# Per-slot work order on the Vector, Scalar and GpSimd queues around the hidden-layer pipeline, with a new schedule for the top-k rounds and warm-up counts

A Trainium2 kernel in raw Bass, reviewed for correctness before it was run.

## The reference

~~~python
import numpy as np
import jax
import jax.numpy as jnp
def _softmax(x, axis=-1):
    return jax.nn.softmax(x, axis=axis)
def _gelu(x):
    return jax.nn.gelu(x, approximate=True)
def _silu(x):
    return jax.nn.silu(x)
def _sigmoid(x):
    return jax.nn.sigmoid(x)
def _layernorm(x, axis=-1, eps=1e-05):
    m = jnp.mean(x, axis=axis, keepdims=True)
    v = jnp.var(x, axis=axis, keepdims=True)
    return (x - m) / jnp.sqrt(v + eps)
def _scatter_add(tgt, idx, src, axis=0):
    return tgt.at[idx].add(src)
def _segment_sum(src, seg, n):
    return jax.ops.segment_sum(src, seg, n)
kernel_name = 'mk_flamingo_gated_d1_seqx_r8_5c7a4e'
def setup_inputs(seed: int=0):
    np.random.seed(seed)
    _w = jnp.asarray
    def _rec_inputs():
        import jax
        import jax.numpy as jnp
        _rk = jax.random.key(seed)
        x = 0.5 + 0.2887 * jax.random.normal(jax.random.fold_in(_rk, 1), (4, 256, 256), jnp.float32)
        _lenS = 256 - jax.random.randint(jax.random.fold_in(_rk, 7), (4,), 0, max(1, 256 // 4) + 1, jnp.int32)
        _lenS2 = 256 - jax.random.randint(jax.random.fold_in(_rk, 8), (4,), 0, max(1, 256 // 4) + 1, jnp.int32)
        _ctx_512P = jax.random.normal(jax.random.fold_in(_rk, 11), (4, 16, 64), jnp.float32)
        _ctx_512c = jax.random.dirichlet(jax.random.fold_in(_rk, 511), 0.3 * jnp.ones((16,), jnp.float32), (4, 256))
        _ctx_512t = jnp.einsum('bsk,bkd->bsd', _ctx_512c, _ctx_512P)
        _ctx_512t = _ctx_512t * jax.lax.rsqrt(jnp.mean(jnp.square(_ctx_512t)) + 1e-12) * 0.953939
        ctx_512 = -0.000392918 + 0.999932 * (_ctx_512t + 0.3 * jax.random.normal(jax.random.fold_in(_rk, 611), (4, 256, 64), jnp.float32))
        _g = jax.random.normal(jax.random.fold_in(_rk, 9001), (2, 1), jnp.float32)
        _g = jnp.sign(_g) * jnp.maximum(jnp.abs(_g), 1.0) + (_g == 0) * 1.0
        g_xattn = _g[0]
        g_ffn = _g[1]
        return (x, ctx_512, g_xattn, g_ffn)
    x, ctx_512, g_xattn, g_ffn = _rec_inputs()
    def _L0_xattn_setup():
        import jax, jax.numpy as jnp
        import numpy as np
        B, N, D = (16, 256, 64)
        H = 4
        TOP_K_RATIO = 0.3
        key = jax.random.key(seed)
        k1, k2, k3, k4 = jax.random.split(key, 4)
        h = jax.random.normal(k1, (B, N, D), dtype=jnp.float32)
        adj_raw = jax.random.uniform(k2, (B, N, N), dtype=jnp.float32)
        lim = 1.0 / np.sqrt(D)
        Wq = jax.random.uniform(k3, (D, D), minval=-lim, maxval=lim, dtype=jnp.float32)
        Wk = jax.random.uniform(k4, (D, D), minval=-lim, maxval=lim, dtype=jnp.float32)
        gamma_raw = jnp.float32(-0.85)
        return {'h': h, 'adj_raw': adj_raw, 'Wq': Wq, 'Wk': Wk, 'gamma_raw': gamma_raw}
    _L0_xattn_all = _L0_xattn_setup()
    _L0_xattn_in = {k: v for k, v in _L0_xattn_all.items() if k in ('Wq', 'Wk', 'gamma_raw')}
    del _L0_xattn_all
    def _L0_ffn_setup():
        import jax, jax.numpy as jnp
        import numpy as np
        B, S, H = (2, 128, 256)
        E, K = (8, 2)
        I = 176
        IS = 704
        WSCALE = 0.02
        key = jax.random.key(seed)
        ks = jax.random.split(key, 9)
        f32 = jnp.float32
        return {'hidden_states': jax.random.normal(ks[0], (B, S, H), dtype=f32), 'gate_w': jax.random.normal(ks[1], (E, H), dtype=f32) * WSCALE, 'w_gate': jax.random.normal(ks[2], (E, H, I), dtype=f32) * WSCALE, 'w_up': jax.random.normal(ks[3], (E, H, I), dtype=f32) * WSCALE, 'w_down': jax.random.normal(ks[4], (E, I, H), dtype=f32) * WSCALE, 'sw_gate': jax.random.normal(ks[5], (H, IS), dtype=f32) * WSCALE, 'sw_up': jax.random.normal(ks[6], (H, IS), dtype=f32) * WSCALE, 'sw_down': jax.random.normal(ks[7], (IS, H), dtype=f32) * WSCALE, 'shared_gate_w': jax.random.normal(ks[8], (H, 1), dtype=f32) * WSCALE}
    _L0_ffn_all = _L0_ffn_setup()
    _L0_ffn_in = {k: v for k, v in _L0_ffn_all.items() if k in ('gate_w', 'w_gate', 'w_up', 'w_down', 'sw_gate', 'sw_up', 'sw_down', 'shared_gate_w')}
    del _L0_ffn_all
    return {'x': x, 'ctx_512': ctx_512, 'g_xattn': g_xattn, 'g_ffn': g_ffn, 'L0_xattn_Wq': _L0_xattn_in['Wq'], 'L0_xattn_Wk': _L0_xattn_in['Wk'], 'L0_xattn_gamma_raw': _L0_xattn_in['gamma_raw'], 'L0_ffn_gate_w': _L0_ffn_in['gate_w'], 'L0_ffn_w_gate': _L0_ffn_in['w_gate'], 'L0_ffn_w_up': _L0_ffn_in['w_up'], 'L0_ffn_w_down': _L0_ffn_in['w_down'], 'L0_ffn_sw_gate': _L0_ffn_in['sw_gate'], 'L0_ffn_sw_up': _L0_ffn_in['sw_up'], 'L0_ffn_sw_down': _L0_ffn_in['sw_down'], 'L0_ffn_shared_gate_w': _L0_ffn_in['shared_gate_w']}
def reference(x, ctx_512, g_xattn, g_ffn, L0_xattn_Wq, L0_xattn_Wk, L0_xattn_gamma_raw, L0_ffn_gate_w, L0_ffn_w_gate, L0_ffn_w_up, L0_ffn_w_down, L0_ffn_sw_gate, L0_ffn_sw_up, L0_ffn_sw_down, L0_ffn_shared_gate_w):
    import jax
    import jax.numpy as jnp
    def _L0_xattn_ref(h, adj_raw, Wq, Wk, gamma_raw):
        import jax, jax.numpy as jnp
        import numpy as np
        B, N, D = (16, 256, 64)
        H = 4
        TOP_K_RATIO = 0.3
        b, n, dm = h.shape
        d = dm // H
        Q = (h @ Wq.T).reshape(b, n, H, d).transpose(0, 2, 1, 3)
        K = (h @ Wk.T).reshape(b, n, H, d).transpose(0, 2, 1, 3)
        sim = jnp.einsum('bhnd,bhmd->bnm', Q, K) / (jnp.sqrt(jnp.float32(d)) * H)
        k = max(1, int(n * TOP_K_RATIO))
        topk_vals = jax.lax.top_k(sim, k)[0]
        threshold = topk_vals[:, :, -1:]
        sparse_mask = (sim >= threshold).astype(sim.dtype)
        A_learned = jax.nn.sigmoid(sim) * sparse_mask
        A_learned = (A_learned + jnp.swapaxes(A_learned, -1, -2)) * 0.5
        gamma = jax.nn.sigmoid(gamma_raw)
        return (1.0 - gamma) * adj_raw + gamma * A_learned
    def _L0_ffn_ref(hidden_states, gate_w, w_gate, w_up, w_down, sw_gate, sw_up, sw_down, shared_gate_w):
        import jax, jax.numpy as jnp
        import numpy as np
        B, S, H = (2, 128, 256)
        E, K = (8, 2)
        I = 176
        IS = 704
        WSCALE = 0.02
        x = hidden_states
        logits = jnp.einsum('bsh,eh->bse', x, gate_w)
        probs = jax.nn.softmax(logits, axis=-1)
        top_w, top_i = jax.lax.top_k(probs, K)
        top_w = top_w / jnp.sum(top_w, axis=-1, keepdims=True)
        onehot = jax.nn.one_hot(top_i, E, dtype=x.dtype)
        combine = jnp.einsum('bsk,bske->bse', top_w, onehot)
        g = jnp.einsum('bsh,ehi->besi', x, w_gate)
        u = jnp.einsum('bsh,ehi->besi', x, w_up)
        h = jax.nn.silu(g) * u
        expert_out = jnp.einsum('besi,eih->besh', h, w_down)
        moe_out = jnp.einsum('besh,bse->bsh', expert_out, combine)
        sh = jax.nn.silu(x @ sw_gate) * (x @ sw_up)
        shared_out = sh @ sw_down
        shared_gate = jax.nn.sigmoid(x @ shared_gate_w)
        return moe_out + shared_out * shared_gate
    x = x + jnp.tanh(g_xattn[0]) * _L0_xattn_ref(ctx_512, _layernorm(x, axis=-1), L0_xattn_Wq, L0_xattn_Wk, L0_xattn_gamma_raw)
    x = x + jnp.tanh(g_ffn[0]) * _L0_ffn_ref(_layernorm(x, axis=-1), L0_ffn_gate_w, L0_ffn_w_gate, L0_ffn_w_up, L0_ffn_w_down, L0_ffn_sw_gate, L0_ffn_sw_up, L0_ffn_sw_down, L0_ffn_shared_gate_w)
    return x
_drawn_inputs = setup_inputs
def setup_inputs(seed=0):
    import zlib
    import numpy as np
    out = dict(_drawn_inputs(seed))
    spreads = {}
    factors = {'L0_ffn_gate_w': 6.78,
     'L0_ffn_w_gate': 5.976,
     'L0_ffn_w_up': 5.918,
     'L0_ffn_w_down': 5.914,
     'L0_ffn_sw_gate': 4.158,
     'L0_ffn_sw_up': 4.136,
     'L0_ffn_sw_down': 4.135,
     'L0_ffn_shared_gate_w': 8.0}
    for name, (base, spread) in spreads.items():
        noise = np.random.default_rng([zlib.crc32(name.encode()), seed]).standard_normal(out[name].shape)
        drawn = base * np.exp(spread * noise) if base else spread * noise
        out[name] = jnp.asarray(drawn.astype(out[name].dtype))
    for name, factor in factors.items():
        out[name] = (out[name] * factor).astype(out[name].dtype)
    return out
~~~

## The kernel before

This version passed the check below.

~~~python
from contextlib import ExitStack
import concourse.bass as bass
from concourse import mybir
ALU = mybir.AluOpType
ACT = mybir.ActivationFunctionType
F32 = mybir.dt.float32
F32R = mybir.dt.float32r
U32 = mybir.dt.uint32
P = 128
NB, NTOK, D, DC = 4, 256, 256, 64
KD = D // P
E, EI, SI = 8, 176, 704
MOE_CH = E * EI // P
CHUNKS = (E * EI + SI) // P
TAIL = E * EI + SI - CHUNKS * P
PAIRS = CHUNKS // 2
SLOTS = PAIRS + 1
TOPK = int(NTOK * 0.3)
ROUNDS = (TOPK + 7) // 8
EPS = 1e-5
CW = 10
CB_WRITES = (MOE_CH + 1) // 2
BIG = 3.0e38
assert 2 * PAIRS == CHUNKS and TAIL == 64 and NTOK == 2 * P
PIECE = 1024
PIECES = []
for _q in range(CHUNKS // 4):
    PIECES += [("gu", 4 * _q), ("gu", 4 * _q + 2), ("wd", 4 * _q)]
PIECES += [("tail", CHUNKS)]
C_IOTA, C_HALF, C_SCAL, C_GW = P, P + 8, P + 9, P + 12
CONST = C_GW + KD * CW
WCOLS = PIECE * (len(PIECES) - 1) + 512
RING = 5
EARLY = 7
WARM_LOAD, WARM_COPY, WARM_TOPK, WARM_Y = 7, 2, 16, 4
def gu_at(chunk):
    n = PIECES.index(("tail", CHUNKS) if chunk == CHUNKS else ("gu", chunk - chunk % 2))
    return n, n * PIECE + (0 if chunk == CHUNKS else 512 * (chunk % 2))
def wd_at(chunk):
    n = PIECES.index(("tail", CHUNKS) if chunk == CHUNKS else ("wd", chunk - chunk % 4))
    return n, n * PIECE + (256 if chunk == CHUNKS else 256 * (chunk % 4))
def build(nc, x, qk_in, sel, const, wpack, out):
    x_v = x.rearrange("b (r p) d -> p (b r) d", p=P)
    out_v = out.rearrange("b (r p) d -> p (b r) d", p=P)
    NSLOT = NB * SLOTS
    with ExitStack() as ctx:
        def sb(name, shape, dt=F32):
            return ctx.enter_context(nc.sbuf_tensor(name, shape, dt))
        def sem(name):
            return ctx.enter_context(nc.semaphore(name))
        def bank(name):
            return ctx.enter_context(nc.psum_tensor(name, [P, 512], F32))
        gate_ps = [bank("gate0"), bank("gate1")]
        up_ps = [bank("up0"), bank("up1")]
        cb_ps = bank("cb")
        down_ps = [bank("down0"), bank("down1")]
        misc_ps = bank("misc")
        xs = sb("xs", [P, 2 * NB, D])
        qk_sb = sb("qk_sb", [DC, 2 * DC + NB * NTOK])
        w_qk = qk_sb[:, 0:2 * DC]
        ctxT = qk_sb[:, 2 * DC:]
        qT = sb("qT", [DC, NB * NTOK])
        kT = sb("kT", [DC, NB * NTOK])
        const_sb = sb("const_sb", [P, CONST])
        ident = const_sb[:, 0:P]
        iota8 = const_sb[:, C_IOTA:C_IOTA + 8]
        minus_half = const_sb[:, C_HALF:C_HALF + 1]
        scal_sb = const_sb[:, C_SCAL:C_SCAL + 3]
        gw_raw = const_sb[:, C_GW:C_GW + KD * CW]
        idle = sb("idle", [P, 512], mybir.dt.bfloat16)
        tscal = sb("tscal", [P, 3])
        coef = sb("coef", [P, 4])
        c_res, c_adj, c_ffn = coef[:, 1:2], coef[:, 2:3], tscal[:, 1:2]
        gw_hi = sb("gw_hi", [P, KD * CW], F32R)
        gw_lo = sb("gw_lo", [P, KD * CW], F32R)
        sel_raw = sb("sel_raw", [2 * CW, MOE_CH * P])
        sel_r = sb("sel_r", [2 * CW, MOE_CH * P], F32R)
        shared_w = sb("shared_w", [P, NB, 2])
        raw = sb("raw", [P, RING, PIECE])
        w_hi = sb("w_hi", [P, WCOLS], F32R)
        w_lo = sb("w_lo", [P, WCOLS], F32R)
        sim = sb("sim", [P, 2, NTOK])
        work = sb("work", [P, 2, NTOK])
        top8 = sb("top8", [P, 2, 8])
        th1 = sb("th1", [P, 2, NTOK])
        adj = sb("adj", [P, 2, NTOK])
        st1 = sb("st1", [P, 2, 6])
        mv1 = sb("mv1", [P, NB, 2, 2])
        ln1 = sb("ln1", [P, NB, 4, 2])
        st2 = sb("st2", [P, 2, 6])
        mv2 = sb("mv2", [P, 2, 2])
        rs2 = sb("rs2", [P, 2, 2])
        y = sb("y", [P, 2, D])
        yT_hi = sb("yT_hi", [P, NB, 2 * NTOK], F32R)
        yT_lo = sb("yT_lo", [P, NB, 2 * NTOK], F32R)
        lg = sb("lg", [P, 2, CW])
        lmax = sb("lmax", [P, 2, 8])
        lidx = sb("lidx", [P, 2, 8], U32)
        lidf = sb("lidf", [P, 2, 8])
        dz = sb("dz", [P, 2, 2])
        tdz = sb("tdz", [P, 2, 2])
        wts = sb("wts", [P, 2, 3])
        pick = sb("pick", [P, 2, 8])
        comb = sb("comb", [P, 2, CW])
        comb_split = sb("comb_split", [P, 2, 2 * CW])
        cT = sb("cT", [2 * CW, NB * NTOK], F32R)
        act_in = sb("act_in", [P, 1])
        act_out = sb("act_out", [P, 1])
        silu_sb = sb("silu_sb", [P, 2, 512])
        h32 = sb("h32", [P, 2, 512])
        h_hi = sb("h_hi", [P, 3, 512], F32R)
        h_lo = sb("h_lo", [P, 3, 512], F32R)
        comb_hi = sb("comb_hi", [P, 2, CW], F32R)
        qk0_in, ctx_in, sel_in, const_in = (sem(n) for n in ("qk0_in", "ctx_in", "sel_in", "const_in"))
        x_in = [sem(f"x_in{b}") for b in range(NB)]
        raw_in = [sem(f"raw_in{s}") for s in range(RING)]
        out_sent = sem("out_sent")
        qk_ready, sim_ready, adjT_ready, yT_ready, logit_ready, cT_ready = (sem(n) for n in (
            "qk_ready", "sim_ready", "adjT_ready", "yT_ready", "logit_ready", "cT_ready"))
        gu_ready, cb_ready, down_done = sem("gu_ready"), sem("cb_ready"), sem("down_done")
        tscal_done, q_copied, sim_copied, tanh_done, th1_done, base_done, sel_done = (sem(n) for n in (
            "tscal_done", "q_copied", "sim_copied", "tanh_done", "th1_done", "base_done", "sel_done"))
        yhi_done, tdz_done, cT_copied, silu_done, hhi_done, whi_done = (sem(n) for n in (
            "yhi_done", "tdz_done", "cT_copied", "silu_done", "hhi_done", "whi_done"))
        zeroed, xstat_step, mv1_done, topk_step, adj_done, x2a_done, x2_done = (sem(n) for n in (
            "zeroed", "xstat_step", "mv1_done", "topk_step", "adj_done", "x2a_done", "x2_done"))
        stat2_step, mv2_done, y_done, ylo_done, route_step, dz_done, comb_done = (sem(n) for n in (
            "stat2_step", "mv2_done", "y_done", "ylo_done", "route_step", "dz_done", "comb_done"))
        t2_done, hid_done, moe_added, out_done, k_copied, shared_done = (sem(n) for n in (
            "t2_done", "hid_done", "moe_added", "out_done", "k_copied", "shared_done"))
        gw_split, coef_step, ln1_step, ln1_done = (sem(n) for n in (
            "gw_split", "coef_step", "ln1_step", "ln1_done"))
        rs2_step, rs2_done, wlo_done, hlo_done = (sem(n) for n in (
            "rs2_step", "rs2_done", "wlo_done", "hlo_done"))
        def sim_bank(b, r):
            if b == 0 and r == 1:
                return down_ps[1][:, 0:NTOK]
            return (down_ps[1] if b == 1 else misc_ps)[:, r * NTOK:(r + 1) * NTOK]
        def qk_bank(b):
            return (up_ps[1], gate_ps[0], gate_ps[1], up_ps[0])[b]
        def hidden_made(eng, s):
            if s % SLOTS < CB_WRITES:
                eng.wait_ge(hid_done, s // SLOTS * CB_WRITES + s % SLOTS + 1)
            else:
                eng.wait_ge(t2_done, s + 1)
        block = ctx.enter_context(nc.Block())
        @block.sync
        def _(sp):
            first = 2 * DC + NTOK
            sp.dma_start(qk_sb[:, 0:first], qk_in[:, 0:first]).then_inc(qk0_in, 16)
            sp.dma_start(xs[:, 0:2, :], x_v[:, 0:2, :]).then_inc(x_in[0], 16)
            for n in range(len(PIECES)):
                if n >= RING:
                    sp.wait_ge(wlo_done, n - RING + 1)
                w = min(PIECE, WCOLS - n * PIECE)
                sp.dma_start(raw[:, n % RING, 0:w], wpack[:, n * PIECE:n * PIECE + w]).then_inc(raw_in[n % RING], 16)
                if n == 0:
                    sp.dma_start(qk_sb[:, first:], qk_in[:, first:]).then_inc(ctx_in, 16)
                if 1 <= n < NB:
                    b = n
                    sp.dma_start(xs[:, 2 * b:2 * b + 2, :], x_v[:, 2 * b:2 * b + 2, :]).then_inc(x_in[b], 16)
            for i in range(2 * NB):
                sp.wait_ge(out_done, i + 1)
                sp.dma_start(out_v[:, i, :], xs[:, i, :]).then_inc(out_sent, 16)
            sp.wait_ge(out_sent, 16 * 2 * NB)
        @block.tensor
        def _(pe):
            def query_key(b, ps):
                pe.matmul(ps[:, 0:NTOK], w_qk, ctxT[:, b * NTOK:(b + 1) * NTOK],
                          start=True, stop=True).then_inc(qk_ready, 1)
            def similarity(b):
                pe.wait_ge(q_copied, b + 1)
                pe.wait_ge(k_copied, b + 1)
                for r in range(2):
                    i = 2 * b + r
                    pe.matmul(sim_bank(b, r), qT[:, i * P:(i + 1) * P], kT[:, b * NTOK:(b + 1) * NTOK],
                              start=True, stop=True).then_inc(sim_ready, 1)
            def transpose_adj(b):
                pe.wait_ge(adj_done, 2 * (b + 1))
                for r in range(2):
                    for c in range(2):
                        last = pe.transpose(misc_ps[:, r * NTOK + c * P:r * NTOK + (c + 1) * P],
                                            adj[:, c, r * P:(r + 1) * P], ident)
                last.then_inc(adjT_ready, 1)
            def transpose_y(b):
                pe.wait_ge(y_done, 2 * (b + 1))
                for k in range(KD):
                    for r in range(2):
                        last = pe.transpose(misc_ps[:, k * NTOK + r * P:k * NTOK + (r + 1) * P],
                                            y[:, r, k * P:(k + 1) * P], ident)
                last.then_inc(yT_ready, 1)
            def logits(b):
                pe.wait_ge(yhi_done, b + 1)
                pe.wait_ge(ylo_done, b + 1)
                pe.wait_ge(gw_split, 2)
                for r in range(2):
                    for k in range(KD):
                        at = slice(k * NTOK + r * P, k * NTOK + (r + 1) * P)
                        gk = slice(k * CW, (k + 1) * CW)
                        for n, (a, w) in enumerate(((yT_hi, gw_hi), (yT_hi, gw_lo), (yT_lo, gw_hi))):
                            last = pe.matmul(misc_ps[:, r * CW:(r + 1) * CW], a[:, b, at], w[:, gk],
                                             start=(k == 0 and n == 0), stop=(k == KD - 1 and n == 2))
                last.then_inc(logit_ready, 1)
            def transpose_comb(b):
                pe.wait_ge(comb_done, b + 1)
                for r in range(2):
                    last = pe.transpose(misc_ps[0:2 * CW, r * P:(r + 1) * P], comb_split[:, r, :], ident)
                last.then_inc(cT_ready, 1)
            def gate_up(s, between=None):
                g, m = s // SLOTS, s % SLOTS
                if m == 0:
                    pe.wait_ge(yhi_done, g + 1)
                if s >= 2:
                    pe.wait_ge(silu_done, s - 1)
                    pe.wait_ge(t2_done, s - 1)
                chunks = (2 * m, 2 * m + 1) if m < PAIRS else (CHUNKS,)
                for q, c in enumerate(chunks):
                    n, col = gu_at(c)
                    if g == 0:
                        pe.wait_ge(whi_done, n + 1)
                        pe.wait_ge(wlo_done, n + 1)
                    for half, dst in enumerate((gate_ps, up_ps) if m < PAIRS else (gate_ps,)):
                        passes = [(w, yT_hi, k) for k in range(KD) for w in (w_hi, w_lo)]
                        passes += [(w_hi, yT_lo, k) for k in range(KD)]
                        for t, (w, a, k) in enumerate(passes):
                            wk = slice(col + (half * KD + k) * P, col + (half * KD + k + 1) * P)
                            if m == 0 and q == 0 and half == 0 and t == 2 * KD:
                                pe.wait_ge(ylo_done, g + 1)
                            last = pe.matmul(dst[s % 2][:, q * NTOK:(q + 1) * NTOK], w[:, wk],
                                             a[:, g, k * NTOK:(k + 1) * NTOK],
                                             start=(t == 0), stop=(t == len(passes) - 1))
                    if q == 0 and between is not None:
                        between()
                last.then_inc(gu_ready, 1)
            def spread_c(s):
                g, m = s // SLOTS, s % SLOTS
                if m >= CB_WRITES:
                    return
                if m == 0:
                    pe.wait_ge(cT_copied, g + 1)
                    pe.wait_ge(sel_done, 1)
                if s >= 1:
                    pe.wait_ge(hid_done, g * CB_WRITES + m)
                for j in range(2 * m, min(2 * m + 2, MOE_CH)):
                    q = j % 2
                    last = pe.matmul(cb_ps[:, q * NTOK:(q + 1) * NTOK], sel_r[:, j * P:(j + 1) * P],
                                     cT[:, g * NTOK:(g + 1) * NTOK], start=True, stop=True)
                last.then_inc(cb_ready, 1)
            def down(s, between=None):
                g, m = s // SLOTS, s % SLOTS
                pe.wait_ge(hhi_done, s + 1)
                pe.wait_ge(hlo_done, s + 1)
                if m == 0 and g >= 1:
                    pe.wait_ge(moe_added, g)
                if m == MOE_CH // 2 and g >= 1:
                    pe.wait_ge(out_done, 2 * g)
                if s == MOE_CH // 2:
                    pe.wait_ge(sim_copied, 4)
                chunks = (2 * m, 2 * m + 1) if m < PAIRS else (CHUNKS,)
                for q, c in enumerate(chunks):
                    n, col = wd_at(c)
                    if g == 0:
                        pe.wait_ge(whi_done, n + 1)
                        pe.wait_ge(wlo_done, n + 1)
                    rows = slice(0, P) if c < CHUNKS else slice(P - TAIL, P)
                    wc = slice(col, col + D)
                    for r in range(2):
                        at = slice(q * NTOK + r * P, q * NTOK + (r + 1) * P)
                        for t, (h, w) in enumerate(((h_hi, w_hi), (h_hi, w_lo), (h_lo, w_hi))):
                            last = pe.matmul(down_ps[c >= MOE_CH][:, r * D:(r + 1) * D], h[rows, s % 3, at], w[rows, wc],
                                             start=(c in (0, MOE_CH) and r == 0 and t == 0),
                                             stop=(c in (MOE_CH - 1, CHUNKS) and t == 2),
                                             skip_group_check=True)
                    if q == 0 and between is not None:
                        between()
                last.then_inc(down_done, 1)
            def keep_warm(n):
                for _ in range(n):
                    pe.matmul(cb_ps[:, :], idle[:, 0:P], idle[:, :], start=True, stop=True)
            pe.wait_ge(zeroed, 1)
            keep_warm(WARM_LOAD)
            pe.wait_ge(qk0_in, 16)
            query_key(0, qk_bank(0))
            keep_warm(WARM_COPY)
            similarity(0)
            pe.wait_ge(topk_step, 4 * (ROUNDS - 4))
            keep_warm(WARM_TOPK)
            pe.wait_ge(const_in, 16)
            transpose_adj(0)
            pe.wait_ge(ctx_in, 16)
            for b in range(1, NB):
                query_key(b, qk_bank(b))
            similarity(1)
            keep_warm(WARM_Y)
            pe.wait_ge(x2_done, 1)
            transpose_y(0)
            pe.wait_ge(q_copied, NB)
            pe.wait_ge(k_copied, NB)
            gate_up(0, between=lambda: logits(0))
            gate_up(1, between=lambda: transpose_comb(0))
            spread_c(0)
            for s in range(2, NSLOT):
                g, m = s // SLOTS, s % SLOTS
                gate_up(s)
                if m == 5 and g + 1 < NB:
                    pe.wait_ge(cT_copied, g + 1)
                    transpose_adj(g + 1)
                if m == 6 and g + 2 < NB:
                    pe.wait_ge(x2_done, g + 2)
                    similarity(g + 2)
                if m == 7 and g + 1 < NB:
                    if g + 2 < NB:
                        pe.wait_ge(sim_copied, 2 * (g + 3))
                    transpose_y(g + 1)
                if m == 8 and g + 1 < NB:
                    logits(g + 1)
                if s == 2:
                    spread_c(1)
                down(s - 2, between=(lambda: transpose_comb(g)) if m == 0 else None)
                spread_c(s)
            down(NSLOT - 2)
            down(NSLOT - 1)
        @block.scalar
        def _(act):
            def weights_hi(n):
                w = min(PIECE, WCOLS - n * PIECE)
                act.wait_ge(raw_in[n % RING], 16 * (n // RING + 1))
                act.activation(w_hi[:, n * PIECE:n * PIECE + w], raw[:, n % RING, 0:w], ACT.Copy).then_inc(whi_done, 1)
            def copy_q(b):
                act.wait_ge(qk_ready, b + 1)
                act.activation(qT[:, b * NTOK:(b + 1) * NTOK], qk_bank(b)[0:DC, 0:NTOK], ACT.Copy).then_inc(q_copied, 1)
            def copy_k(b):
                act.activation(kT[:, b * NTOK:(b + 1) * NTOK], qk_bank(b)[DC:2 * DC, 0:NTOK], ACT.Copy).then_inc(k_copied, 1)
            def copy_sim(b):
                if b >= 1:
                    act.wait_ge(adj_done, 2 * b)
                for r in range(2):
                    act.wait_ge(sim_ready, 2 * b + (r + 1 if b == 0 else 2))
                    act.activation(sim[:, r, :], sim_bank(b, r), ACT.Copy).then_inc(sim_copied, 1)
            def tanh_sim(b):
                act.wait_ge(sim_copied, 2 * b + 2)
                act.activation(th1[:, :, :], sim[:, :, :], ACT.Tanh, scale=1.0 / 32).then_inc(tanh_done, 1)
                act.wait_ge(tanh_done, b + 1)
                act.activation(th1[:, :, :], th1[:, :, :], ACT.Copy, bias=1.0).then_inc(th1_done, 1)
            def residual_base(b):
                act.wait_ge(ln1_done, b + 1)
                for r in range(2):
                    act.activation(xs[:, 2 * b + r, :], xs[:, 2 * b + r, :], ACT.Identity,
                                   bias=ln1[:, b, 3, r:r + 1], scale=ln1[:, b, 2, r:r + 1]).then_inc(base_done, 1)
            def split_y(b):
                act.wait_ge(yT_ready, b + 1)
                act.activation(yT_hi[:, b, :], misc_ps[:, :], ACT.Copy).then_inc(yhi_done, 1)
            def silu(s):
                act.wait_ge(gu_ready, s + 1)
                if s >= 2:
                    act.wait_ge(t2_done, s - 1)
                if s % SLOTS < PAIRS:
                    act.activation(silu_sb[:, s % 2, :], gate_ps[s % 2][:, :], ACT.Silu).then_inc(silu_done, 1)
                else:
                    act.activation(silu_sb[P - TAIL:P, s % 2, 0:NTOK], gate_ps[s % 2][0:TAIL, 0:NTOK],
                                   ACT.Silu).then_inc(silu_done, 1)
            def hidden_hi(s):
                hidden_made(act, s)
                if s >= 3:
                    act.wait_ge(down_done, s - 2)
                rows, cols = (slice(0, P), 512) if s % SLOTS < PAIRS else (slice(P - TAIL, P), NTOK)
                act.activation(h_hi[rows, s % 3, 0:cols], h32[rows, s % 2, 0:cols], ACT.Copy).then_inc(hhi_done, 1)
            act.wait_ge(zeroed, 2)
            act.activation(act_out[:, :], act_in[:, :], ACT.Silu)
            copy_q(0)
            copy_sim(0)
            tanh_sim(0)
            act.wait_ge(const_in, 16)
            act.activation(tscal[:, 0:2], scal_sb[:, 0:2], ACT.Tanh).then_inc(tscal_done, 1)
            act.activation(tscal[:, 2:3], scal_sb[:, 2:3], ACT.Tanh, scale=0.5).then_inc(tscal_done, 1)
            for n in range(EARLY):
                weights_hi(n)
                if n == 2:
                    residual_base(0)
                if n == 4:
                    act.wait_ge(sel_in, 16)
                    act.activation(sel_r[:, :], sel_raw[:, :], ACT.Copy).then_inc(sel_done, 1)
            for b in range(1, NB):
                copy_q(b)
                copy_k(b)
            copy_sim(1)
            split_y(0)
            tanh_sim(1)
            residual_base(1)
            for s in range(NSLOT):
                g, m = s // SLOTS, s % SLOTS
                if m == 0:
                    act.wait_ge(dz_done, g + 1)
                    act.activation(tdz[:, :, :], dz[:, :, :], ACT.Tanh, scale=0.5).then_inc(tdz_done, 1)
                silu(s)
                if s == (0 if g >= 1 else 1) + g * SLOTS:
                    act.wait_ge(cT_ready, g + 1)
                    act.activation(cT[:, g * NTOK:(g + 1) * NTOK], misc_ps[0:2 * CW, 0:NTOK], ACT.Copy).then_inc(cT_copied, 1)
                if g == 0 and EARLY + m < len(PIECES):
                    weights_hi(EARLY + m)
                if m == 3 and g >= 1 and g + 1 < NB:
                    residual_base(g + 1)
                if m == 6 and g + 2 < NB:
                    copy_sim(g + 2)
                    tanh_sim(g + 2)
                if m == 7 and g + 1 < NB:
                    split_y(g + 1)
                for late in {0: (), 1: (0,), 2: (1, 2)}.get(s, (s,)):
                    hidden_hi(late)
        @block.vector
        def _(dve):
            def stats(tile, st, mv, step, done, count):
                for r in range(2):
                    dve.bn_stats(st[:, r, :], tile[:, r, :]).then_inc(step, 1)
                for r in range(2):
                    dve.wait_ge(step, 2 * count + r + 1)
                    dve.bn_aggr(mv[:, r, :], st[:, r, :]).then_inc(done, 1)
            def x_stats(b):
                dve.wait_ge(x_in[b], 16)
                if b >= 1:
                    dve.wait_ge(mv1_done, 2 * b)
                stats(xs[:, 2 * b:2 * b + 2, :], st1, mv1[:, b, :, :], xstat_step, mv1_done, b)
            def topk_rounds(b, first, end):
                def follow(n):
                    if n >= 2:
                        dve.wait_ge(topk_step, n - 1)
                for k in range(first, end):
                    n = b * (4 * ROUNDS - 2) + 4 * k
                    for r in range(2):
                        if k == 0:
                            dve.wait_ge(sim_copied, 2 * b + r + 1)
                        follow(n + r)
                        dve.max(top8[:, r, :], (sim if k == 0 else work)[:, r, :]).then_inc(topk_step, 1)
                    if k < ROUNDS - 1:
                        for r in range(2):
                            follow(n + 2 + r)
                            dve.match_replace(work[:, r, :], top8[:, r, :], (sim if k == 0 else work)[:, r, :],
                                              -BIG).then_inc(topk_step, 1)
            def adjacency(b):
                kth = TOPK - 8 * (ROUNDS - 1) - 1
                dve.wait_ge(th1_done, b + 1)
                if b >= 1:
                    dve.wait_ge(adjT_ready, b)
                for r in range(2):
                    dve.wait_ge(topk_step, (b + 1) * (4 * ROUNDS - 2) - 1 + r)
                    dve.scalar_tensor_tensor(adj[:, r, :], sim[:, r, :], top8[:, r, kth:kth + 1], th1[:, r, :],
                                             ALU.is_ge, ALU.mult).then_inc(adj_done, 1)
                dve.wait_ge(adj_done, 2 * (b + 1))
                dve.wait_ge(base_done, 2 * (b + 1))
                xb = xs[:, 2 * b:2 * b + 2, :]
                dve.scalar_tensor_tensor(xb, adj[:, :, :], c_adj, xb, ALU.mult, ALU.add).then_inc(x2a_done, 1)
            def finish_x2(b):
                xb = xs[:, 2 * b:2 * b + 2, :]
                dve.wait_ge(x2a_done, b + 1)
                dve.wait_ge(adjT_ready, b + 1)
                dve.scalar_tensor_tensor(xb, misc_ps[:, :].rearrange("p (r n) -> p r n", r=2), c_adj, xb,
                                         ALU.mult, ALU.add).then_inc(x2_done, 1)
                dve.wait_ge(x2_done, b + 1)
                stats(xb, st2, mv2, stat2_step, mv2_done, b)
            def normalise(b):
                dve.wait_ge(rs2_done, b + 1)
                if b >= 1:
                    dve.wait_ge(yT_ready, b)
                for r in range(2):
                    dve.tensor_scalar(y[:, r, :], xs[:, 2 * b + r, :], mv2[:, r, 0:1], rs2[:, 1, r:r + 1],
                                      ALU.subtract, ALU.mult).then_inc(y_done, 1)
            def y_lo(b):
                dve.wait_ge(yhi_done, b + 1)
                dve.tensor_tensor(yT_lo[:, b, :], misc_ps[:, :], yT_hi[:, b, :].bitcast(F32),
                                  ALU.subtract).then_inc(ylo_done, 1)
            ROUTE = 15
            def route_first(b):
                n = b * ROUTE
                dve.wait_ge(logit_ready, b + 1)
                dve.tensor_copy(lg[:, :, :], misc_ps[:, 0:2 * CW].rearrange("p (r e) -> p r e", r=2)).then_inc(route_step, 1)
                dve.wait_ge(route_step, n + 1)
                for r in range(2):
                    dve.max(lmax[:, r, :], lg[:, r, 0:E]).then_inc(route_step, 1)
                dve.wait_ge(route_step, n + 3)
                dve.tensor_tensor(dz[:, :, 0:1], lmax[:, :, 0:1], lmax[:, :, 1:2], ALU.subtract).then_inc(route_step, 1)
                dve.wait_ge(route_step, n + 4)
                dve.tensor_copy(dz[:, :, 1:2], lg[:, :, E:E + 1]).then_inc(dz_done, 1)
                for r in range(2):
                    dve.max_index(lidx[:, r, :], lmax[:, r, :], lg[:, r, 0:E]).then_inc(route_step, 1)
                dve.wait_ge(route_step, n + 6)
                dve.tensor_copy(lidf[:, :, :], lidx[:, :, :]).then_inc(route_step, 1)
            def route_second(b):
                n = b * ROUTE + 7
                dve.wait_ge(tdz_done, b + 1)
                dve.tensor_scalar(wts[:, :, 0:2], tdz[:, :, :], 0.5, 0.5, ALU.mult, ALU.add).then_inc(route_step, 1)
                dve.tensor_scalar(wts[:, :, 2:3], tdz[:, :, 0:1], -0.5, 0.5, ALU.mult, ALU.add).then_inc(route_step, 1)
                dve.wait_ge(route_step, n + 2)
                for r in range(2):
                    dve.tensor_scalar(pick[:, r, :], iota8, lidf[:, r, 0:1], wts[:, r, 0:1],
                                      ALU.is_equal, ALU.mult).then_inc(route_step, 1)
                    dve.tensor_scalar(comb[:, r, 0:E], iota8, lidf[:, r, 1:2], wts[:, r, 2:3],
                                      ALU.is_equal, ALU.mult).then_inc(route_step, 1)
                dve.tensor_scalar(shared_w[:, b, :], wts[:, :, 1], c_ffn, None, ALU.mult).then_inc(shared_done, 1)
                dve.wait_ge(route_step, n + 6)
                dve.tensor_tensor(comb[:, :, 0:E], comb[:, :, 0:E], pick[:, :, :], ALU.add).then_inc(route_step, 1)
                dve.wait_ge(route_step, n + 7)
                dve.tensor_copy(comb_hi[:, :, :], comb[:, :, :]).then_inc(route_step, 1)
                dve.wait_ge(route_step, n + 8)
                if b >= 1:
                    dve.wait_ge(cT_ready, b)
                dve.tensor_copy(comb_split[:, :, 0:CW], comb_hi[:, :, :].bitcast(F32))
                dve.tensor_tensor(comb_split[:, :, CW:2 * CW], comb[:, :, :], comb_hi[:, :, :].bitcast(F32),
                                  ALU.subtract).then_inc(comb_done, 1)
            def hidden_up(s):
                g, m = s // SLOTS, s % SLOTS
                rows, cols, up = (slice(0, P), 512, up_ps) if m < PAIRS else (slice(P - TAIL, P), NTOK, gate_ps)
                dve.wait_ge(silu_done, s + 1)
                if s >= 2:
                    dve.wait_ge(hlo_done, s - 1)
                h = h32[rows, s % 2, 0:cols]
                dve.tensor_tensor(h, silu_sb[rows, s % 2, 0:cols], up[s % 2][rows, 0:cols], ALU.mult).then_inc(t2_done, 1)
            def hidden_c(s):
                g, m = s // SLOTS, s % SLOTS
                if m >= CB_WRITES:
                    return
                dve.wait_ge(t2_done, s + 1)
                dve.wait_ge(cb_ready, g * CB_WRITES + m + 1)
                moe = h32[:, s % 2, 0:NTOK * min(2, MOE_CH - 2 * m)]
                dve.tensor_tensor(moe, moe, cb_ps[:, 0:moe.shape[1]], ALU.mult).then_inc(hid_done, 1)
            def add_moe(b):
                xb = xs[:, 2 * b:2 * b + 2, :]
                dve.wait_ge(down_done, SLOTS * b + MOE_CH // 2 + 1)
                dve.scalar_tensor_tensor(xb, down_ps[0][:, :].rearrange("p (r n) -> p r n", r=2), c_ffn, xb,
                                         ALU.mult, ALU.add).then_inc(moe_added, 1)
            def add_shared(b):
                dve.wait_ge(moe_added, b + 1)
                dve.wait_ge(shared_done, b + 1)
                dve.wait_ge(down_done, SLOTS * (b + 1))
                for r in range(2):
                    xr = xs[:, 2 * b + r, :]
                    dve.scalar_tensor_tensor(xr, down_ps[1][:, r * D:(r + 1) * D], shared_w[:, b, r:r + 1], xr,
                                             ALU.mult, ALU.add).then_inc(out_done, 1)
            dve.memset(idle[:, :], 0.0).then_inc(zeroed, 1)
            dve.memset(act_in[:, :], 0.0).then_inc(zeroed, 1)
            dve.memset(comb[:, :, :], 0.0).then_inc(zeroed, 1)
            dve.wait_ge(qk_ready, 1)
            dve.tensor_copy(kT[:, 0:NTOK], qk_bank(0)[DC:2 * DC, 0:NTOK]).then_inc(k_copied, 1)
            x_stats(0)
            topk_rounds(0, 0, ROUNDS)
            adjacency(0)
            finish_x2(0)
            normalise(0)
            y_lo(0)
            x_stats(1)
            dve.wait_ge(zeroed, 3)
            for s in range(NSLOT):
                g, m = s // SLOTS, s % SLOTS
                b = g + 1
                if m == 0:
                    route_first(g)
                    if g >= 1:
                        add_moe(g - 1)
                    else:
                        topk_rounds(b, 0, 1)
                    route_second(g)
                    if b < NB:
                        topk_rounds(b, 1 if g == 0 else 0, 2)
                if b < NB:
                    if 1 <= m <= 4:
                        topk_rounds(b, 2 * m, 2 * m + 2)
                    if m == 5:
                        adjacency(b)
                    if m == 6:
                        finish_x2(b)
                    if m == 7:
                        normalise(b)
                    if m == 8:
                        y_lo(b)
                        if b + 1 < NB:
                            x_stats(b + 1)
                if s == 2:
                    hidden_c(1)
                hidden_up(s)
                if s == 1:
                    hidden_c(0)
                if s >= 2:
                    hidden_c(s)
                if m == 2 and g >= 1:
                    add_shared(g - 1)
            add_moe(NB - 1)
            add_shared(NB - 1)
        @block.gpsimd
        def _(pool):
            def ln1_coefficients(b):
                v = ln1[:, b, :, :]
                n = 4 * b
                pool.wait_ge(mv1_done, 2 * (b + 1))
                pool.tensor_scalar(v[:, 0, :], mv1[:, b, :, 1], EPS, None, ALU.add).then_inc(ln1_step, 1)
                pool.wait_ge(ln1_step, n + 1)
                pool.tensor_tensor(v[:, 1, :], v[:, 0, :], half_col, ALU.pow).then_inc(ln1_step, 1)
                pool.wait_ge(ln1_step, n + 2)
                pool.tensor_scalar(v[:, 1, :], v[:, 1, :], c_res, None, ALU.mult).then_inc(ln1_step, 1)
                pool.wait_ge(ln1_step, n + 3)
                pool.tensor_scalar(v[:, 2, :], v[:, 1, :], 1.0, None, ALU.add)
                pool.tensor_tensor(v[:, 3, :], v[:, 1, :], mv1[:, b, :, 0], ALU.mult).then_inc(ln1_step, 1)
                pool.wait_ge(ln1_step, n + 4)
                pool.tensor_scalar(v[:, 3, :], v[:, 3, :], -1.0, None, ALU.mult).then_inc(ln1_done, 1)
            def rstd2(b):
                pool.wait_ge(mv2_done, 2 * (b + 1))
                pool.tensor_scalar(rs2[:, 0, :], mv2[:, :, 1], EPS, None, ALU.add).then_inc(rs2_step, 1)
                pool.wait_ge(rs2_step, b + 1)
                pool.tensor_tensor(rs2[:, 1, :], rs2[:, 0, :], half_col, ALU.pow).then_inc(rs2_done, 1)
            def weights_lo(n):
                w = min(PIECE, WCOLS - n * PIECE)
                cols = slice(n * PIECE, n * PIECE + w)
                pool.wait_ge(whi_done, n + 1)
                pool.tensor_tensor(w_lo[:, cols], raw[:, n % RING, 0:w], w_hi[:, cols].bitcast(F32),
                                   ALU.subtract).then_inc(wlo_done, 1)
            def hidden_lo(s):
                rows, cols = (slice(0, P), 512) if s % SLOTS < PAIRS else (slice(P - TAIL, P), NTOK)
                pool.wait_ge(hhi_done, s + 1)
                if s % SLOTS == PAIRS:
                    pool.wait_ge(hlo_done, s)
                pool.tensor_tensor(h_lo[rows, s % 3, 0:cols], h32[rows, s % 2, 0:cols],
                                   h_hi[rows, s % 3, 0:cols].bitcast(F32), ALU.subtract).then_inc(hlo_done, 1)
                if s % SLOTS == PAIRS:
                    pool.wait_ge(hlo_done, s + 1)
            half_col = minus_half.to_broadcast([P, 2])
            pool.dma_start(const_sb[:, :], const).then_inc(const_in, 16)
            pool.dma_start(sel_raw[:, :], sel).then_inc(sel_in, 16)
            pool.wait_ge(tscal_done, 2)
            pool.tensor_scalar(coef[:, 3:4], tscal[:, 2:3], 0.125, 0.125, ALU.mult, ALU.add).then_inc(coef_step, 1)
            pool.tensor_scalar(coef[:, 0:1], tscal[:, 2:3], -0.5, 0.5, ALU.mult, ALU.add).then_inc(coef_step, 1)
            pool.wait_ge(coef_step, 2)
            pool.tensor_tensor(coef[:, 2:3], coef[:, 3:4], tscal[:, 0:1], ALU.mult).then_inc(coef_step, 1)
            pool.tensor_tensor(coef[:, 1:2], coef[:, 0:1], tscal[:, 0:1], ALU.mult).then_inc(coef_step, 1)
            pool.wait_ge(coef_step, 4)
            ln1_coefficients(0)
            pool.tensor_copy(gw_hi[:, :], gw_raw).then_inc(gw_split, 1)
            pool.wait_ge(gw_split, 1)
            pool.tensor_tensor(gw_lo[:, :], gw_raw, gw_hi[:, :].bitcast(F32), ALU.subtract).then_inc(gw_split, 1)
            for n in range(EARLY):
                weights_lo(n)
                if n == EARLY - 3:
                    rstd2(0)
            ln1_coefficients(1)
            for s in range(NSLOT):
                g, m = s // SLOTS, s % SLOTS
                if g == 0 and EARLY + m < len(PIECES):
                    weights_lo(EARLY + m)
                if m == 1 and g >= 1 and g + 1 < NB:
                    ln1_coefficients(g + 1)
                if m == 6 and g + 1 < NB:
                    rstd2(g + 1)
                for late in {0: (), 1: (0,), 2: (1, 2)}.get(s, (s,)):
                    hidden_lo(late)
_SHAPE = (NB, NTOK, D)
def kernel(x, ctx_512, g_xattn, g_ffn, L0_xattn_Wq, L0_xattn_Wk, L0_xattn_gamma_raw, L0_ffn_gate_w, L0_ffn_w_gate,
           L0_ffn_w_up, L0_ffn_w_down, L0_ffn_sw_gate, L0_ffn_sw_up, L0_ffn_sw_down, L0_ffn_shared_gate_w):
    import numpy as np
    import concourse.bacc as bacc
    from concourse.bass_utils import run_bass_kernel_spmd
    f = np.float32
    a = np.asarray
    gate = np.concatenate([a(L0_ffn_w_gate).transpose(1, 0, 2).reshape(D, E * EI), a(L0_ffn_sw_gate)], axis=1)
    up = np.concatenate([a(L0_ffn_w_up).transpose(1, 0, 2).reshape(D, E * EI), a(L0_ffn_sw_up)], axis=1)
    down = np.concatenate([a(L0_ffn_w_down).reshape(E * EI, D), a(L0_ffn_sw_down)], axis=0)
    whole = CHUNKS * P
    gu = np.stack([gate[:, :whole], up[:, :whole]]).reshape(2, KD, P, CHUNKS, P).transpose(2, 3, 0, 1, 4)
    wd = down[:whole].reshape(CHUNKS, P, D).transpose(1, 0, 2)
    wpack = np.zeros((P, WCOLS), f)
    for n, (kind, c) in enumerate(PIECES):
        at = n * PIECE
        if kind == "gu":
            wpack[:, at:at + PIECE] = gu[:, c:c + 2].reshape(P, PIECE)
        elif kind == "wd":
            wpack[:, at:at + PIECE] = wd[:, c:c + 4].reshape(P, PIECE)
        else:
            both = np.concatenate([gate[:, whole:], up[:, whole:]], axis=1)
            wpack[:, at:at + 256] = both.reshape(KD, P, P).transpose(1, 0, 2).reshape(P, KD * P)
            wpack[P - TAIL:, at + 256:at + 512] = down[whole:]
    const = np.zeros((P, CONST), f)
    const[:, 0:P] = np.eye(P, dtype=f)
    const[:, C_IOTA:C_IOTA + 8] = np.arange(8, dtype=f)
    const[:, C_HALF] = -0.5
    for n, v in enumerate((g_xattn, g_ffn, L0_xattn_gamma_raw)):
        const[:, C_SCAL + n] = a(v).reshape(-1)[0]
    gw = const[:, C_GW:].reshape(P, KD, CW)
    gw[:, :, 0:E] = a(L0_ffn_gate_w).T.reshape(KD, P, E).transpose(1, 0, 2)
    gw[:, :, E] = a(L0_ffn_shared_gate_w).reshape(KD, P).T
    const[:, C_GW:] = gw.reshape(P, KD * CW)
    sel = np.zeros((2, CW, MOE_CH * P), f)
    sel[:, np.arange(E * EI) // EI, np.arange(E * EI)] = 1
    arrays = {
        "x": np.ascontiguousarray(x),
        "qk_in": np.concatenate([a(L0_xattn_Wq).T, a(L0_xattn_Wk).T,
                                 a(ctx_512).transpose(2, 0, 1).reshape(DC, NB * NTOK)], axis=1),
        "sel": sel.reshape(2 * CW, MOE_CH * P),
        "const": const,
        "wpack": wpack,
    }
    nc = bacc.Bacc("TRN2", target_bir_lowering=False, num_devices=1)
    aps = [nc.dram_tensor(n, v.shape, mybir.dt.from_np(v.dtype), kind="ExternalInput").ap() for n, v in arrays.items()]
    out = nc.dram_tensor("out", _SHAPE, F32, kind="ExternalOutput").ap()
    build(nc, *aps, out)
    r = run_bass_kernel_spmd(nc, [arrays], core_ids=[0])
    return r.results[0]["out"]
~~~

## The change

The change puts the hidden-layer work of each slot (`hidden_up`, `hidden_c`, `hidden_lo`) ahead of the side work for the next batch, so that the matmul pipeline is fed sooner. The top-k rounds are spread by the tables `TOPK_FIRST` and `TOPK_LATER`, with round 0 pulled forward to just before the slot loop or to slot 7 of the previous batch. `residual_base(1)` moves into slot 3, `x_stats` into slot 6, and the copy of `cT` for batch 0 ahead of `silu(1)`. The warm-up matmul counts are retuned to match.

~~~diff
--- before.py
+++ after.py
@@ -18,8 +18,10 @@
 TOPK = int(NTOK * 0.3)
 ROUNDS = (TOPK + 7) // 8
 EPS = 1e-5
 CW = 10
+TOPK_FIRST = [1, 2, 3, 4, 6, 8, ROUNDS]
+TOPK_LATER = [1, 2, 4, 6, 8, ROUNDS]
 CB_WRITES = (MOE_CH + 1) // 2
 BIG = 3.0e38
 assert 2 * PAIRS == CHUNKS and TAIL == 64 and NTOK == 2 * P
 PIECE = 1024
@@ -31,9 +33,9 @@
 CONST = C_GW + KD * CW
 WCOLS = PIECE * (len(PIECES) - 1) + 512
 RING = 5
 EARLY = 7
-WARM_LOAD, WARM_COPY, WARM_TOPK, WARM_Y = 7, 2, 16, 4
+WARM_LOAD, WARM_COPY, WARM_TOPK, WARM_Y = 7, 3, 14, 7
 def gu_at(chunk):
     n = PIECES.index(("tail", CHUNKS) if chunk == CHUNKS else ("gu", chunk - chunk % 2))
     return n, n * PIECE + (0 if chunk == CHUNKS else 512 * (chunk % 2))
 def wd_at(chunk):
@@ -349,8 +351,11 @@
                                    bias=ln1[:, b, 3, r:r + 1], scale=ln1[:, b, 2, r:r + 1]).then_inc(base_done, 1)
             def split_y(b):
                 act.wait_ge(yT_ready, b + 1)
                 act.activation(yT_hi[:, b, :], misc_ps[:, :], ACT.Copy).then_inc(yhi_done, 1)
+            def copy_cT(b):
+                act.wait_ge(cT_ready, b + 1)
+                act.activation(cT[:, b * NTOK:(b + 1) * NTOK], misc_ps[0:2 * CW, 0:NTOK], ACT.Copy).then_inc(cT_copied, 1)
             def silu(s):
                 act.wait_ge(gu_ready, s + 1)
                 if s >= 2:
                     act.wait_ge(t2_done, s - 1)
@@ -385,21 +390,21 @@
                 copy_k(b)
             copy_sim(1)
             split_y(0)
             tanh_sim(1)
-            residual_base(1)
             for s in range(NSLOT):
                 g, m = s // SLOTS, s % SLOTS
                 if m == 0:
                     act.wait_ge(dz_done, g + 1)
                     act.activation(tdz[:, :, :], dz[:, :, :], ACT.Tanh, scale=0.5).then_inc(tdz_done, 1)
+                if s == 1:
+                    copy_cT(0)
                 silu(s)
-                if s == (0 if g >= 1 else 1) + g * SLOTS:
-                    act.wait_ge(cT_ready, g + 1)
-                    act.activation(cT[:, g * NTOK:(g + 1) * NTOK], misc_ps[0:2 * CW, 0:NTOK], ACT.Copy).then_inc(cT_copied, 1)
+                if m == 0 and g >= 1:
+                    copy_cT(g)
                 if g == 0 and EARLY + m < len(PIECES):
                     weights_hi(EARLY + m)
-                if m == 3 and g >= 1 and g + 1 < NB:
+                if m == 3 and g + 1 < NB:
                     residual_base(g + 1)
                 if m == 6 and g + 2 < NB:
                     copy_sim(g + 2)
                     tanh_sim(g + 2)
@@ -547,40 +552,40 @@
             normalise(0)
             y_lo(0)
             x_stats(1)
             dve.wait_ge(zeroed, 3)
+            topk_rounds(1, 0, 1)
             for s in range(NSLOT):
                 g, m = s // SLOTS, s % SLOTS
                 b = g + 1
                 if m == 0:
                     route_first(g)
                     if g >= 1:
                         add_moe(g - 1)
-                    else:
-                        topk_rounds(b, 0, 1)
                     route_second(g)
-                    if b < NB:
-                        topk_rounds(b, 1 if g == 0 else 0, 2)
-                if b < NB:
-                    if 1 <= m <= 4:
-                        topk_rounds(b, 2 * m, 2 * m + 2)
-                    if m == 5:
-                        adjacency(b)
-                    if m == 6:
-                        finish_x2(b)
-                    if m == 7:
-                        normalise(b)
-                    if m == 8:
-                        y_lo(b)
-                        if b + 1 < NB:
-                            x_stats(b + 1)
                 if s == 2:
                     hidden_c(1)
                 hidden_up(s)
                 if s == 1:
                     hidden_c(0)
                 if s >= 2:
                     hidden_c(s)
+                if b < NB:
+                    rounds = (TOPK_FIRST if g == 0 else TOPK_LATER)[m:m + 2]
+                    if rounds[0:1] < rounds[1:2]:
+                        topk_rounds(b, rounds[0], rounds[1])
+                    if m == 5:
+                        adjacency(b)
+                    if m == 6:
+                        finish_x2(b)
+                        if b + 1 < NB:
+                            x_stats(b + 1)
+                    if m == 7:
+                        normalise(b)
+                        if b + 1 < NB:
+                            topk_rounds(b + 1, 0, 1)
+                    if m == 8:
+                        y_lo(b)
                 if m == 2 and g >= 1:
                     add_shared(g - 1)
             add_moe(NB - 1)
             add_shared(NB - 1)
@@ -640,16 +645,16 @@
                     rstd2(0)
             ln1_coefficients(1)
             for s in range(NSLOT):
                 g, m = s // SLOTS, s % SLOTS
+                for late in {0: (), 1: (0,), 2: (1, 2)}.get(s, (s,)):
+                    hidden_lo(late)
                 if g == 0 and EARLY + m < len(PIECES):
                     weights_lo(EARLY + m)
                 if m == 1 and g >= 1 and g + 1 < NB:
                     ln1_coefficients(g + 1)
                 if m == 6 and g + 1 < NB:
                     rstd2(g + 1)
-                for late in {0: (), 1: (0,), 2: (1, 2)}.get(s, (s,)):
-                    hidden_lo(late)
 _SHAPE = (NB, NTOK, D)
 def kernel(x, ctx_512, g_xattn, g_ffn, L0_xattn_Wq, L0_xattn_Wk, L0_xattn_gamma_raw, L0_ffn_gate_w, L0_ffn_w_gate,
            L0_ffn_w_up, L0_ffn_w_down, L0_ffn_sw_gate, L0_ffn_sw_up, L0_ffn_sw_down, L0_ffn_shared_gate_w):
     import numpy as np
~~~

## The check

The check is the build for the chip, then a run in the instruction-level simulator with its race detector on. The run must end, and the outputs must be finite and agree with the reference within bounds. The ways it can end:

A. it passes
B. a data race: two accesses to the same memory (SBUF, PSUM or DRAM) that nothing orders, a PSUM bank conflict among them
C. a semaphore race: a wait that different increments can meet, or an increment or clear that is not ordered with a wait and can change what the wait sees
D. deadlock or hang: instructions wait on each other for ever, whether the build finds the cycle, the simulator stops, or the run times out
E. NaN or inf turns up in an output or on the way
F. wrong values: finite, but they differ from the reference by more than the check allows
G. a read of memory that was never written or still holds another tile's data, or an access out of bounds
H. the build refuses the kernel: no space, an operand or instruction that the hardware rules do not allow, or a check of the builder such as low-precision accumulation
I. the chip stops the program with an error

## The review, before the run

Constants: `MOE_CH` = 11, `PAIRS` = 8, `SLOTS` = 9, `CB_WRITES` = 6, `ROUNDS` = 10, 13 pieces. The tensor queue's program order is untouched apart from the `WARM_*` counts, so each moved wait has to be checked against that order.

**Order of `adjacency` against `hidden_c` in slot 5 (least trusted).** In slot s the tensor queue runs `gate_up(s)`, then at `m == 5` `transpose_adj(g + 1)`, then `down(s - 2)`, then `spread_c(s)`. `transpose_adj` opens with `pe.wait_ge(adj_done, 2 * (b + 1))`. For s = 5 that is b = 1, so it needs `adj_done` >= 4. `adjacency(0)` has supplied 2, and only `adjacency(1)` supplies the other two.

On the vector queue `adjacency(b)` used to precede `hidden_up(s)`. It now follows `hidden_c(s)`. Slot 5 does not take the early return `if m >= CB_WRITES`, because 5 < 6. So `hidden_c(5)` executes `dve.wait_ge(cb_ready, g * CB_WRITES + m + 1)`, which is `cb_ready` >= 6.

Counting `cb_ready`: `spread_c(0)` to `spread_c(4)` give one increment each, five in all. The sixth is the `last.then_inc(cb_ready, 1)` of `spread_c(5)`, over chunk 10 only. The tensor queue issues it after `transpose_adj(1)`.

- The tensor queue waits for `adj_done` = 4, which `adjacency(1)` must provide.
- The vector queue waits for `cb_ready` = 6 in front of `adjacency(1)`, which `spread_c(5)` must provide.

Each queue is in order and no other instruction increments either semaphore, so neither wait can be met. The scalar queue then stops in `hidden_hi(5)`, whose `hidden_made` wants `hid_done` >= 6. GpSimd stops in `hidden_lo(5)`, and the sync queue on `out_done`. The Trainium skill's page on debugging hangs lists an unsatisfiable set of semaphore waits among the usual causes of a kernel-level hang, and this is one.

**Does anything fail earlier?** Slots 0 to 4 make progress:
- `copy_cT(0)` before `silu(1)` waits for `cT_ready`. `transpose_comb(0)` sits inside `gate_up(1)` and needs only `comb_done`, from vector slot 0.
- `hidden_c(0)` and `hidden_c(1)` keep their special places. `spread_c(0)` and `spread_c(1)` are issued before any tensor wait that depends on them.
- `hidden_c(2)` to `hidden_c(4)` wait for `spread_c` of the same slot, with only `gate_up(s)`, `down(s - 2)` and, in slot 2, `spread_c(1)` before it. Their inputs are ready.

**Top-k tables.** For batch 1 the ranges are 0–1, 1–2, 2–3, 3–4, 4–6, 6–8, 8–10. For later batches they are 0–1, 1–2, 2–4, 4–6, 6–8, 8–10. Each of the ten rounds runs once, and past the end the slice comparison is false. The `topk_step` numbering (38 per batch) does not depend on the split.

**Buffers.** `top8`, `work` and `sim`: round 0 of the next batch follows `adjacency`, which waits for its own `adj_done`, and `copy_sim` also waits for `adj_done`. `xs`: `residual_base(1)` waits for `ln1_done`, which follows the statistics. `st1` is guarded by `mv1_done` in `x_stats`.

**GpSimd reorder.** `hidden_lo` now precedes `weights_lo`. Pieces 7 to 11 become available in slots 0 to 4, before `gate_up(5)`, `down(4)`, `gate_up(6)`, `gate_up(7)` and `down(6)` need them. This closes no cycle of its own.

**Other moved slots.** At `m == 6`, 7 and 8, `hidden_c` returns at once and `gate_up(s)` precedes the dependent tensor wait. `finish_x2`, `normalise` and `y_lo` would be safe after `hidden_up`. Only `m == 5` combines a live `hidden_c` with a tensor wait that precedes its `spread_c` and that work now behind that `hidden_c` must meet.

**Numerics, shapes, PSUM.** No operand or arithmetic changes. `keep_warm` still writes `cb_ps` before its first real use, on the same queue.

A 1%, B 2%, C 1%, D 94%, E 0.5%, F 0.5%, G 0.5%, H 0.3%, I 0.2%.

Forecast: D

## The result

The version deadlocked.

~~~text
DeadlockException: Deadlock detected!
simulate(): machine quiescent with 26 timeline(s) still parked — deadlock:
  core 0 I-1878: parked on SemWait { wait: SyncWait { sync_type: semaphore, id: 151, ant_name: Some("hid_done"), wait_mode: sem_ge_imm, wait_value: Some(6), wait_reg: None }, receive_overhead_ns: 4 }
  core 0 I-2352: parked on SemWait { wait: SyncWait { sync_type: semaphore, id: 121, ant_name: Some("cb_ready"), wait_mode: sem_ge_imm, wait_value: Some(6), wait_reg: None }, receive_overhead_ns: 7 }
  core 0 I-2354: parked on DeviceAcquire { device: Engine { engine: DVE, component: WAIT_STAGE }, role: OTHER, parts: DeviceParts { mask: 65535, mode: 0 } }
  core 0 I-2356: parked on DeviceAcquire { device: Engine { engine: DVE, component: WAIT_STAGE }, role: OTHER, parts: DeviceParts { mask: 65535, mode: 0 } }
  core 0 I-2358: parked on DeviceAcquire { device: Engine { engine: DVE, component: WAIT_STAGE }, role: OTHER, parts: DeviceParts { mask: 65535, mode: 0 } }
  core 0 I-2360: parked on DeviceAcquire { device: Engine { engine: DVE, component: WAIT_STAGE }, role: OTHER, parts: DeviceParts { mask: 65535, mode: 0 } }
  core 0 I-2362: parked on DeviceAcquire { device: Engine { engine: DVE, component: WAIT_STAGE }, role: OTHER, parts: DeviceParts { mask: 65535, mode: 0 } }
  core 0 I-2364: parked on DeviceAcquire { device: Engine { engine: DVE, component: WAIT_STAGE }, role: OTHER, parts: DeviceParts { mask: 65535, mode: 0 } }
  core 0 I-2367: parked on DeviceAcquire { device: Engine { engine: DVE, component: WAIT_STAGE }, role: OTHER, parts: DeviceParts { mask: 65535, mode: 0 } }
  core 0 I-2949: parked on SemWait { wait: SyncWait { sync_type: semaphore, id: 134, ant_name: Some("hhi_done"), wait_mode: sem_ge_imm, wait_value: Some(6), wait_reg: None }, receive_overhead_ns: 35 }
  core 0 I-2951: parked on DeviceAcquire { device: Engine { engine: Pool, component: WAIT_STAGE }, role: OTHER, parts: DeviceParts { mask: 65535, mode: 0 } }
  core 0 I-2953: parked on DeviceAcquire { device: Engine { engine: Pool, component: WAIT_STAGE }, role: OTHER, parts: DeviceParts { mask: 65535, mode: 0 } }
  core 0 I-2955: parked on DeviceAcquire { device: Engine { engine: Pool, component: WAIT_STAGE }, role: OTHER, parts: DeviceParts { mask: 65535, mode: 0 } }
  core 0 I-2957: parked on DeviceAcquire { device: Engine { engine: Pool, component: WAIT_STAGE }, role: OTHER, parts: DeviceParts { mask: 65535, mode: 0 } }
  core 0 I-2959: parked on DeviceAcquire { device: Engine { engine: Pool, component: WAIT_STAGE }, role: OTHER, parts: DeviceParts { mask: 65535, mode: 0 } }
[cut]
~~~

## The repair

A later version passed the same check. Against the failing version:

~~~diff
--- before.py
+++ after.py
@@ -564,11 +564,12 @@
                     route_second(g)
                 if s == 2:
                     hidden_c(1)
-                hidden_up(s)
-                if s == 1:
-                    hidden_c(0)
-                if s >= 2:
-                    hidden_c(s)
+                if m <= 1:
+                    hidden_up(s)
+                    if s == 1:
+                        hidden_c(0)
+                    if s >= 2:
+                        hidden_c(s)
                 if b < NB:
                     rounds = (TOPK_FIRST if g == 0 else TOPK_LATER)[m:m + 2]
                     if rounds[0:1] < rounds[1:2]:
@@ -585,6 +586,9 @@
                             topk_rounds(b + 1, 0, 1)
                     if m == 8:
                         y_lo(b)
+                if m >= 2:
+                    hidden_up(s)
+                    hidden_c(s)
                 if m == 2 and g >= 1:
                     add_shared(g - 1)
             add_moe(NB - 1)
~~~

## Which parts matter

Each of these was run through the same check:

- only the part of the repair at lines 567 to 571 (from `hidden_up(s)`) of the failing version: deadlocked, as before
- only the part of the repair at lines 588 to 588 (from `if m == 2 and g >= 1:`) of the failing version: failed with a data race ("RaceCondition: Single-core race (core 0) / WRITE(h32) without proper synchronization with prior op READ(h32) which is Pool instruction #39, but this WRITE is only synchronized with Pool instructions through #36. / Prior Instruction I-3069 :  PL TensorTensor wait:S[hhi_done]>=3 out=[dt.float32r@h_lo_set+1024:[[1536, 128], [1, 512]]] in=[dt.float32@h32_set:[[1024, 128], [1, 512]], dt.float32@h_hi_set+1024:[[1536, 128], [1, 512]]] op=AluOpType.subtract  update:S[hlo_done]++1")

## Why

The fault is the new position of `hidden_up(s)` and `hidden_c(s)` on the vector queue: in front of `adjacency(b)` in slot 5. The version that passed ran `adjacency(b)` first.

**The two queues in code order, s = 5 (g = 0, m = 5, b = 1)**

- Tensor: `gate_up(5)`, `transpose_adj(1)`, `down(3)`, `spread_c(5)`.
- Vector: `hidden_up(5)`, `hidden_c(5)`, `topk_rounds(1, 8, 10)`, `adjacency(1)`.

**Tensor waits for vector.** `transpose_adj(1)` opens with `pe.wait_ge(adj_done, 2 * (b + 1))`, so it needs 4. `adjacency(0)` has given 2. The other two come from `adjacency(1)`, which sits behind `hidden_c(5)`.

**Vector waits for tensor.** `if m >= CB_WRITES:` does not return, because 5 < 6. `hidden_c(5)` then waits at `dve.wait_ge(cb_ready, g * CB_WRITES + m + 1)`, which is 6. `spread_c(0)` to `spread_c(4)` give five. The sixth comes from `spread_c(5)`, which sits behind `transpose_adj(1)`. Neither queue can move.

**The report.** I-2352 is parked on `cb_ready` with `wait_value: Some(6)`, which is `hidden_c(5)`. The seven lines after it are parked on the DVE wait stage. The `hid_done` 6 is the value `hidden_made` asks for at s = 5, and the `hhi_done` 6 is `hidden_lo(5)`; both are consequences. The list is cut and shows no tensor wait, so that half of the cycle rests on the code.

**The repair.** For `m >= 2` both calls go after the side work, so `adjacency(1)` precedes `hidden_c(5)`. The tensor queue then passes `transpose_adj(1)` and reaches `spread_c(5)`. This removes the cycle rather than quieting the checker. By the code, s = 14 and s = 23 held the same pattern (`adj_done` 6 and 8, `cb_ready` 12 and 18); the failing run never reached them, and the repair covers them.

**The part runs.** Both hunks are needed, because together they move one pair of calls.

- Lines 567 to 571 alone restrict the calls to `m <= 1`, so `hidden_up(2)` never runs. By the code `spread_c(3)` then waits for a third `hid_done` that nobody gives. The outcome is again a deadlock, by the code at another place; its report is not shown.
- Line 588 alone leaves the old calls and adds a second pair for `m >= 2`. The read in the race waits for `hhi_done` >= 3, so it is `hidden_lo(2)`. By the code the second `hidden_up(2)` rewrites the same half of `h32`, having waited on GpSimd no further than `hlo_done` >= 1, which is `hidden_lo(0)`. In the code the GpSimd compute instructions after that one are `weights_lo(8)`, `hidden_lo(1)` and `hidden_lo(2)`, which fits #36 against #39. The first `hidden_c(5)` still precedes `adjacency(1)` there, so this run says nothing of a cure.

**Not involved.** The `TOPK_*` tables, the `WARM_*` counts, `copy_cT`, the moves of `residual_base`, `x_stats` and round 0, and the GpSimd reorder all stay unchanged in the version that passed.

**Not settled.** By the code only m = 5 joins a live `hidden_c` to a tensor wait, ahead of its `spread_c`, that work now behind that `hidden_c` must meet, so restoring the order at m = 5 alone should be enough (not run). The repair also restores it at m = 2 to 4 and 6 to 8; no run shows whether that was needed.

## On a chip

It should hang on a chip too: two queues that run these instructions in program order each hold a semaphore wait whose missing increments lie behind the other's wait. This rests on the code and on the Trainium skill's page "Debugging Trainium Hangs", which names unsatisfiable semaphore waits as a cause of kernel hangs; no chip run is shown.

## The review in hindsight

The review was right, in cause and letter. The deciding step was to list the tensor queue's order within a slot and set it beside the vector queue's new order: `transpose_adj(g + 1)` ahead of `spread_c(s)`, `hidden_c(s)` ahead of `adjacency`. It then counted `cb_ready` to five and `adj_done` to two, and checked that `if m >= CB_WRITES` does not return at m = 5.

The report confirms three of its predictions: the vector queue on `cb_ready` 6, `hidden_made` on `hid_done` 6 and GpSimd in `hidden_lo(5)`, which the report shows parked on `hhi_done` 6.

Two omissions are small. It stayed with s = 5 and did not say that s = 14 and s = 23 carry the same pattern. Its list of GpSimd pieces stops at 11, while piece 12 (the tail) is produced in slot 5, now behind `hidden_lo(5)`. Neither changes the verdict.

## What to carry to other kernels

When work is reordered on one in-order queue, write out the other queue's order for the same trip and look for crossed pairs: a wait here ahead of the increment it was moved past, and there a wait for that increment ahead of the increment that meets the wait here. Do it for each value of the slot index with real counts, because early returns and `if m == ...` branches can leave the crossing in a single slot. When a pair of calls is moved, take out the old place and put in the new one together: here either half alone failed, one by deadlock and one by a data race on `h32`.
